# A change to a kernel

A Trainium2 kernel in raw Bass. Each change is traced through the code before it is run; then its result is given, and at the end why.

## The inputs

From the reference program:

~~~python
kernel_name = 'mk_early_fusion_d1_tok_img768_r4_edd465'
~~~

The reference program's inputs, by name, type and shape:

~~~text
x: float32 [32, 112, 112, 3]
txt: float32 [32, 32, 192]
L0_tok_gamma: float32 [3840]
L0_tok_beta: float32 [3840]
L0_tok_W: float32 [3840, 192]
L0_tok_b: float32 [192]
L0_attn_w_qkv: float32 [576, 192]
L0_attn_w_proj: float32 [192, 192]
L0_attn_b_proj: float32 [192]
L0_ffn_ln1_g: float32 [192]
L0_ffn_ln1_b: float32 [192]
L0_ffn_qkv_w: float32 [576, 192]
L0_ffn_proj_w: float32 [192, 192]
L0_ffn_proj_b: float32 [192]
L0_ffn_ln2_g: float32 [192]
L0_ffn_ln2_b: float32 [192]
L0_ffn_gate_w: float32 [8, 192]
L0_ffn_gate_b: float32 [8]
L0_ffn_w1: float32 [8, 768, 192]
L0_ffn_b1: float32 [8, 768]
L0_ffn_w2: float32 [8, 192, 768]
L0_ffn_b2: float32 [8, 192]
~~~

## The kernel

This version passes the check below. Parts that the changes do not touch are left out, as marked.

~~~python
from contextlib import ExitStack
import concourse.bass as bass
from concourse import mybir
ALU = mybir.AluOpType
ACT = mybir.ActivationFunctionType
AX = mybir.AxisListType
F32 = mybir.dt.float32
F16 = mybir.dt.float16
U32 = mybir.dt.uint32
I32 = mybir.dt.int32
IMAGES = 32
SIDE = 7
PATCHES = SIDE * SIDE
TEXT = 32
SEQ = PATCHES + TEXT
DIM = 192
KC = 96
CHUNKS = DIM // KC
HEADS = 12
HEAD = DIM // HEADS
ROWS = 4
GROUPS = HEADS // ROWS
SLOT = 32
PATCH = 16
CHANNELS = 3
CENTER = PATCH * PATCH * CHANNELS
HALO = 4 * PATCH * CHANNELS
FEATURES = CENTER + HALO
SHIFTS = 5
COPIED = SHIFTS * CENTER
CENTER_CHUNKS = CENTER // KC
FEATURE_CHUNKS = FEATURES // KC
PAIR = 2 * PATCHES
PAIRS = IMAGES // 2
BN = 6
EXPERTS = 8
TOP = 2
HIDDEN = 768
HIDDEN_CHUNKS = HIDDEN // 128
TOKENS = IMAGES * SEQ
TILE = 128
REGION = TOKENS + TILE
TILES = (TOP * TOKENS + EXPERTS * (TILE - 1)) // TILE
ROW = DIM + 2
NOWHERE = 1 << 20
LOGIT_AT, RANK_AT, MAX_AT = 200, 216, 224
BLOCKS = 2
ARRIVAL = (0, 3, 1, 4, 2)
BEHIND = PAIRS - 3 * BLOCKS
MOVE_BEHIND = BEHIND + 2
EARLY = IMAGES - 4
ATTN_LOADS = 16 * (3 * BLOCKS + 1)
EPS = 1e-5
CONSTS = 6
ROUTE_LOADS = 8
SLOTS = 4
W1_SIZE = 2 * CHUNKS * HIDDEN
W2_SIZE = 2 * HIDDEN_CHUNKS * DIM
LISTED = TILES + 1
A_SCALE = 16.0
MAX_SCALE = 4096.0
AV = 2 * HEAD + 1
W_SCALE = 256.0
PRODUCTS = ((0, 0), (0, 1), (1, 0))
HALVES = 2
PER_HALF = HIDDEN_CHUNKS // HALVES
COMBINE = 8
def build(nc, t):
    with ExitStack() as ctx:
        def sb(name, shape, dt=F32):
            return ctx.enter_context(nc.sbuf_tensor(name, shape, dt))
        def sem(name):
            return ctx.enter_context(nc.semaphore(name))
        stream = sb("stream", [SEQ, IMAGES, DIM])
# ... lines 75 to 107 left out
        with ExitStack() as embedding:
            def tmp(name, shape):
                return embedding.enter_context(nc.sbuf_tensor(name, shape, F32))
# ... lines 111 to 116 left out
            with nc.sbuf_tensor("w_scaled", [KC, SHIFTS, CENTER_CHUNKS, DIM], F32) as w_scaled:
# ... lines 118 to 127 left out
        with ExitStack() as attention:
            def tmp(name, shape, dt=F32):
                return attention.enter_context(nc.sbuf_tensor(name, shape, dt))
# ... lines 131 to 200 left out
        got = sb("got", [SEQ, 2, TOP, COMBINE, DIM])
        ps_s = ctx.enter_context(nc.psum_tensor("ps_s", [128, ROWS, 512], F32))
        ps_q = ctx.enter_context(nc.psum_tensor("ps_q", [128, 512], F32))
        ps_a = ctx.enter_context(nc.psum_tensor("ps_a", [128, 512], F32))
        ps_o = ctx.enter_context(nc.psum_tensor("ps_o", [128, 512], F32))
        ps_v = ctx.enter_context(nc.psum_tensor("ps_v", [128, 512], F32))
        consts = sem("consts")
        ident_zero = sem("ident_zero")
        mpad_zero = sem("mpad_zero")
        small_in = sem("small_in")
        w_in = sem("w_in")
        shift_in = [sem(f"shift_in{s}") for s in range(SHIFTS)]
        whole_scaled = sem("whole_scaled")
        finishing = sem("finishing")
        pix_in = [sem(f"pix_in{p}") for p in range(2)]
        pixT_in = [sem(f"pixT_in{p}") for p in range(2)]
        pix_used = sem("pix_used")
        attn_in = sem("attn_in")
        text_in = sem("text_in")
        scaled = sem("scaled")
        scaled_pool = sem("scaled_pool")
        folded = sem("folded")
        offset_step = sem("offset_step")
        sums_ps = sem("sums_ps")
        sums_out = sem("sums_out")
        emb_ps = sem("emb_ps")
        emb_raw = sem("emb_raw")
        dve_step = sem("dve_step")
        var_ready = sem("var_ready")
# ... lines 230 to 246 left out
        w_lo_ready = sem("w_lo_ready")
# ... lines 248 to 265 left out
        res_done = sem("res_done")
# ... lines 267 to 310 left out
        y_ps = sem("y_ps")
        y_added = sem("y_added")
        ys_ready = sem("ys_ready")
        ticked = sem("ticked")
        ys_out = [sem(f"ys_out{u}") for u in range(SLOTS)]
        got_in = [sem(f"got_in{p}") for p in range(2)]
        summed = sem("summed")
        summing = sem("summing")
        out_done = sem("out_done")
        block = ctx.enter_context(nc.Block())
        def pipeline(eng, step, lags, split=None):
            first, last = lags + lags % 2, IMAGES - 2
            for n in range(first):
                step(n, n % 2, n)
            begin = first // 2
            if split:
                with eng.Fori(begin, begin + EXPERTS) as pair:
                    step(pair * 2, 0, None)
                    split(pair - begin)
                    step(pair * 2 + 1, 1, None)
                begin += EXPERTS
            with eng.Fori(begin, last // 2) as pair:
                step(pair * 2, 0, None)
                step(pair * 2 + 1, 1, None)
            for n in range(last, IMAGES + lags):
                step(n, n % 2, n)
        def tiles(eng, step, table=None, most=()):
            each = len(most)
            bounded = "the tables hold experts below EXPERTS, and rows of their regions or of the padding"
            def body(quad, known):
                values = ()
                if each:
                    loaded = nc.values_load_multi_w_load_instructions(
                        table[0:1, bass.ds(quad * (SLOTS * each), (SLOTS + 1) * each)], engines=(eng.engine,),
                        min_val=0, max_val=max(most), skip_runtime_bounds_check_because=bounded)[1]
                    values = [x if most[i % each] == max(most) else
                              nc.s_assert_within(x, 0, most[i % each],
                                                 skip_runtime_bounds_check_because=bounded)
                              for i, x in enumerate(loaded)]
                for u in range(SLOTS):
                    step(quad * SLOTS + u, u, quad, None if known is None else known * SLOTS + u,
                         values[u * each:(u + 2) * each])
            body(0, 0)
            with eng.Fori(1, TILES // SLOTS - 1) as quad:
                body(quad, None)
            body(TILES // SLOTS - 1, TILES // SLOTS - 1)
        def runs(known, lag):
            return known is None or 0 <= known - lag < IMAGES
        def lag_of(block):
            return (3, 5)[block]
        by_tile = stream[0:PATCHES].rearrange("s (k i) d -> s k i d", i=2)
        def move(eng, k, second, moved, count=1):
            eng.wait_ge(emb_done, k + count)
            eng.dma_start(by_tile[:, bass.ds(k, count), second, :],
                          raw[second * PATCHES:(second + 1) * PATCHES, bass.ds(k, count), :]).then_inc(moved, 16)
        @block.sync
        def _(sp):
            sp.dma_start(gain[:, :], t["gain"]).then_inc(small_in, 16)
            sp.dma_start(shift[:, :], t["shift"]).then_inc(small_in, 16)
            sp.dma_start(b_row[:, :], t["tok_b"]).then_inc(small_in, 16)
            sp.dma_start(w_halo[:, :, :], t["w_halo"]).then_inc(w_in, 16)
            for s in ARRIVAL:
                sp.dma_start(w_center[:, s], t["w_center"][:, s]).then_inc(shift_in[s], 16)
            def load(k, p, known):
                if known is None or known >= 2:
                    sp.wait_ge(pix_used, k - 1)
                    sp.wait_ge(emb_ps, k - 1)
                sp.dma_start(pix[:, p, :], t["pix"][k]).then_inc(pix_in[p], 16)
                sp.dma_start(pixT[:, p, :, :], t["pixT"][k]).then_inc(pixT_in[p], 16)
# ... lines 380 to 393 left out
            for p in range(2):
                sp.wait_ge(emb_moved[p], 16 * (PAIRS - MOVE_BEHIND))
                sp.wait_ge(moved_late[p], 16 * MOVE_BEHIND // 2)
            sp.wait_ge(w_lo_ready, 3 * BLOCKS)
            def load_expert(e):
                sp.dma_start(w1_whole[:, :, :], t["e1"][e]).then_inc(whole_in, 16)
                sp.dma_start(w2_whole[:, :, :], t["e2"][e]).then_inc(whole_in, 16)
# ... lines 401 to 413 left out
            for p in range(2):
                sp.wait_ge(scattered[p], 16 * TOP * IMAGES // 2)
            sp.wait_ge(tables, 5)
            def fetch(j, u, quad, known, row):
                if known is None or known >= SLOTS:
                    sp.wait_ge(ys_out[u], quad * 16)
                sp.dma_start(picked[:, u, :], t["routed"][bass.ds(row[0], TILE), :]).then_inc(picked_in[u], 16)
            tiles(sp, fetch, row_i, (EXPERTS * REGION,))
            for u in range(SLOTS):
                sp.wait_ge(ys_out[u], 16 * TILES // SLOTS)
            for c in range(IMAGES // COMBINE):
                if c >= 2:
                    sp.wait_ge(summed, c - 1)
                for k in range(TOP):
                    sp.dma_start(got[:, c % 2, k], t["results"][k * TOKENS:(k + 1) * TOKENS, :]
                                 .rearrange("(b s) d -> s b d", s=SEQ)[:, c * COMBINE:(c + 1) * COMBINE, :])\
                        .then_inc(got_in[c % 2], 16)
            for c in range(IMAGES // COMBINE):
                sp.wait_ge(summed, c + 1)
                sp.dma_start(t["out"][c * COMBINE:(c + 1) * COMBINE].rearrange("b s d -> s b d"),
                             stream[:, c * COMBINE:(c + 1) * COMBINE, :]).then_inc(out_done, 16)
            sp.wait_ge(out_done, 16 * (IMAGES // COMBINE))
        @block.gpsimd
        def _(pool):
            nc.gpsimd.memset(ident[:, :], 0.0).then_inc(ident_zero, 1)
            nc.gpsimd.memset(ones[:, :], 1.0).then_inc(consts, 1)
            nc.gpsimd.memset(half[:, :], -0.5).then_inc(consts, 1)
            nc.gpsimd.memset(tick[:, :], 0.0).then_inc(ticked, 1)
            nc.gpsimd.memset(minus_one[:, :], -1.0).then_inc(consts, 1)
            nc.gpsimd.memset(eps[:, :], EPS).then_inc(consts, 1)
            pool.wait_ge(ident_zero, 1)
            nc.gpsimd.affine_select(out=ident[:, :], in_=ident[:, :], compare_op=ALU.not_equal, fill=1.0,
                                    base=0, pattern=[[-1, 128]], channel_multiplier=1).then_inc(consts, 1)
            nc.gpsimd.memset(mpad[:, :, :, :, :], 0.0).then_inc(mpad_zero, 1)
            nc.gpsimd.memset(values[:, :, :, HEAD:HEAD + 1], A_SCALE).then_inc(mpad_zero, 1)
            pool.wait_ge(small_in, 48)
            for s in (3, 4):
                pool.wait_ge(shift_in[s], 16)
                nc.gpsimd.tensor_tensor(w_scaled[:, s], w_center[:, s],
                                        gain[:, s * CENTER_CHUNKS:(s + 1) * CENTER_CHUNKS].unsqueeze(2)
                                        .to_broadcast([KC, CENTER_CHUNKS, DIM]), ALU.mult).then_inc(scaled_pool, 1)
            pool.wait_ge(scaled_pool, 2)
            nc.gpsimd.tensor_tensor(w_scaled[:, 3], w_scaled[:, 3], w_scaled[:, 4], ALU.add).then_inc(scaled_pool, 1)
            pool.wait_ge(w_in, 16)
            n = SHIFTS * CENTER_CHUNKS
            nc.gpsimd.tensor_tensor(w_fold[:, CENTER_CHUNKS:, :], w_halo[:, :, :],
                                    gain[:, n:n + 2].unsqueeze(2).to_broadcast([KC, 2, DIM]), ALU.mult)\
                .then_inc(scaled_pool, 1)
            pool.wait_ge(folded, 1)
            n = SHIFTS * CENTER_CHUNKS
            nc.gpsimd.tensor_tensor(w_halo[:, :, :], w_halo[:, :, :],
                                    shift[:, n:n + 2].unsqueeze(2).to_broadcast([KC, 2, DIM]), ALU.mult)\
                .then_inc(offset_step, 1)
            for s in range(SHIFTS):
                nc.gpsimd.tensor_tensor(w_center[:, s], w_center[:, s],
                                        shift[:, s * CENTER_CHUNKS:(s + 1) * CENTER_CHUNKS].unsqueeze(2)
                                        .to_broadcast([KC, CENTER_CHUNKS, DIM]), ALU.mult).then_inc(offset_step, 1)
            for i, (to, of) in enumerate(((0, 1), (2, 3), (0, 4), (0, 2))):
                pool.wait_ge(offset_step, 1 + SHIFTS + i)
                nc.gpsimd.tensor_tensor(w_center[:, to], w_center[:, to], w_center[:, of], ALU.add)\
                    .then_inc(offset_step, 1)
            beta, total = w_center[:, 0], w_center[:, 1]
            rest = CENTER_CHUNKS // 2
            for i, (beta_by, total_of, total_by) in enumerate((
                    (beta[:, rest:], w_fold[:, 0:rest], w_fold[:, rest:CENTER_CHUNKS]),
                    (beta[:, 2:4], total[:, 0:2], total[:, 2:4]),
                    (w_halo[:, :], total[:, 0:2], w_fold[:, CENTER_CHUNKS:]),
                    (beta[:, 1:2], total[:, 0:1], total[:, 1:2]))):
                pool.wait_ge(offset_step, 5 + SHIFTS + 2 * i)
                n = total_of.shape[1]
                nc.gpsimd.tensor_tensor(beta[:, 0:n], beta[:, 0:n], beta_by, ALU.add).then_inc(offset_step, 1)
                nc.gpsimd.tensor_tensor(total[:, 0:n], total_of, total_by, ALU.add).then_inc(offset_step, 1)
            def root_of_half(half_):
                at = slice(half_ * PAIRS // 2, (half_ + 1) * PAIRS // 2)
                pool.wait_ge(var_ready, half_ + 1)
                nc.gpsimd.tensor_tensor(stat[:, 7, at], stat[:, 6, at], half[0:PAIR, at], ALU.pow).then_inc(rstd_ready, 1)
            root_of_half(0)
            for b in range(BLOCKS):
                for i, (whole, parts) in enumerate(((w_qk, w_qk16), (w_v, w_v16), (w_p, w_p16))):
                    pool.wait_ge(w_hi_ready, 3 * b + i + 1)
                    nc.gpsimd.tensor_tensor(parts[:, b, 1], whole[:, b], parts[:, b, 0], ALU.subtract)\
                        .then_inc(w_lo_ready, 1)
            root_of_half(1)
            nc.gpsimd.memset(seen[:, :, :], 0.0).then_inc(consts, 1)
            tt = nc.gpsimd.tensor_tensor
            def then(instruction, count):
                instruction.then_inc(pool_step, 1)
                pool.wait_ge(pool_step, count)
            def norm(i, p, known):
                if known is None or known >= 2:
                    pool.wait_ge(xn_ready, i - 1)
                pool.wait_ge(stats_ready, i + 1)
                then(tt(veps[:, p], mv_x[:, p, 1:2], eps[0:SEQ, :], ALU.add), 3 * i + 1)
                then(tt(rstd[:, p], veps[:, p], half[0:SEQ, 0:1], ALU.pow), 3 * i + 2)
                then(tt(veps[:, p], mv_x[:, p, 0:1], rstd[:, p], ALU.mult), 3 * i + 3)
                tt(nmr[:, p], veps[:, p], minus_one[0:SEQ, :], ALU.mult).then_inc(norm_ready, 1)
            def low_part(block, i, p):
                pool.wait_ge(p_ready, i + block * IMAGES + 1)
                tt(p_lo[:, p], probs[:, :, :, :], p_hi[:, p], ALU.subtract).then_inc(p_lo_ready, 1)
            def step(n, p, known):
                if runs(known, 1):
                    low_part(0, n - 1, 1 - p)
                if runs(known, -1):
                    norm(n + 1, 1 - p, None if known is None else known + 1)
# ... lines 518 to 520 left out
            for first, last in ((0, EARLY), (EARLY, IMAGES)):
                pool.wait_ge(mv2_ready, last)
                n = slice(first, last)
                mean, var = mv2[:, n, 0], mv2[:, n, 1]
# ... lines 525 to 533 left out
            def root(i, p):
                pool.wait_ge(stats_t, i + IMAGES + 1)
                tt(veps_t[:, p], mv_t[:, p, 1:2], eps[0:SEQ, :], ALU.add).then_inc(root_t, 1)
                pool.wait_ge(root_t, 4 * i + 1)
                tt(rstd_s[:, p], veps_t[:, p], half[0:SEQ, 0:1], ALU.pow).then_inc(root_t, 1)
                pool.wait_ge(root_t, 4 * i + 2)
                tt(mr_s[:, p], mv_t[:, p, 0:1], rstd_s[:, p], ALU.mult).then_inc(root_t, 1)
                pool.wait_ge(root_t, 4 * i + 3)
            def keep(i, p):
                tt(nmr_t[:, i], mr_s[:, p], minus_one[0:SEQ, :], ALU.mult)
                tt(rstd_t[:, i], rstd_s[:, p], ones[0:SEQ, 0:1], ALU.mult).then_inc(kept, 1)
                tt(stream[:, i, :], stream[:, i, :], inner[:, i, :], ALU.add).then_inc(res_done, 1)
            def step(n, p, known):
                if runs(known, 1):
                    low_part(1, n - 1, 1 - p)
                if runs(known, 2):
                    root(n - 2, p)
                if runs(known, 5):
                    pool.wait_ge(slots_ready, n - 4)
                    pool.wait_ge(rows_filled, n - 4)
                if runs(known, 2):
                    tt(nmr_s[:, p], mr_s[:, p], minus_one[0:SEQ, :], ALU.mult).then_inc(root_t, 1)
                    keep(n - 2, p)
                if runs(known, 5):
                    for k in range(TOP):
                        nc.gpsimd.indirect_dma_start(
                            out=t["routed"], out_offset=bass.IndirectOffsetOnAxis(ap=slot[:, 1 - p, k:k + 1], axis=0),
                            in_=rows[:, 1 - p, k, :], in_offset=None).then_inc(scattered[1 - p], 16)
            pipeline(pool, step, 5)
            def send(j, u, quad, known, _):
                pool.wait_ge(ys_ready, j + 1)
                pool.wait_ge(ticked, j + 1)
                tt(tick[:, :], minus_one[0:1, :], eps[0:1, :], ALU.mult).then_inc(ticked, 1)
                nc.gpsimd.indirect_dma_start(
                    out=t["results"],
                    out_offset=bass.IndirectOffsetOnAxis(ap=picked[:, u, DIM + 1:DIM + 2].bitcast(U32), axis=0),
                    in_=ys[:, u, :], in_offset=None, bounds_check=TOP * TOKENS - 1, oob_is_err=False)\
                    .then_inc(ys_out[u], 16)
            tiles(pool, send)
        @block.scalar
        def _(act):
            act.dma_start(stream[PATCHES:SEQ, :, :], t["txt"]).then_inc(text_in, 16)
            act.dma_start(slot_rows[:, :], t["slot_rows"]).then_inc(attn_in, 16)
            act.wait_ge(folded, 1)
            for b in range(BLOCKS):
                act.dma_start(w_qk[:, b], t["qk"][b]).then_inc(attn_in, 16)
                act.dma_start(w_v[:, b], t["v"][b]).then_inc(attn_in, 16)
                act.dma_start(w_p[:, b], t["p"][b]).then_inc(attn_in, 16)
            def stage(k, p):
                act.wait_ge(emb_ps, k + 1)
                nc.scalar.copy(raw[:, k, :], (ps_q, ps_a)[p][0:PAIR, 0:DIM]).then_inc(emb_raw, 1)
# ... lines 585 to 589 left out
            nc.scalar.copy(bias_all[:, :], ps_v[0:PAIR, DIM:2 * DIM]).then_inc(sums_out, 1)
            act.wait_ge(attn_in, ATTN_LOADS)
            weights = [(b, whole, parts) for b in range(BLOCKS)
                       for whole, parts in ((w_qk, w_qk16), (w_v, w_v16), (w_p, w_p16))]
# ... lines 594 to 603 left out
            def normalize(block, i, p):
                if block == 0:
                    act.wait_ge(norm_ready, i + 1)
                    nc.scalar.activation(xn[:, p], stream[:, i, :], ACT.Identity,
                                         bias=nmr[:, p], scale=rstd[:, p]).then_inc(xn_ready, 1)
                    return
                nc.scalar.activation(xn[:, p], stream[:, i, :], ACT.Identity,
                                     bias=nmr2_b[:, i], scale=scale2_b[:, i]).then_inc(xn_ready, 1)
                nc.scalar.activation(inner[:, i, :], stream[:, i, :], ACT.Identity,
                                     bias=nmr_b[:, i], scale=rstd_b[:, i]).then_inc(inner_ready, 1)
            def step(block, n, p, known):
                base = block * IMAGES
                if block and known == lag_of(block):
                    act.wait_ge(norms_ready, 2)
                if runs(known, 0):
                    act.wait_ge(aT_ps, n + base + 1)
                    src = ps_a[0:KC, 0:CHUNKS * SEQ].rearrange("k (c s) -> k c s", c=CHUNKS)
                    if block == 0:
                        nc.scalar.copy(aT[:, p, 0], src).then_inc(aT_hi_ready, 1)
                    else:
                        for c in range(CHUNKS):
                            last = nc.scalar.activation(a32[:, c], src[:, c], ACT.Identity,
                                                        bias=affine[:, 0, 1, c:c + 1], scale=affine[:, 0, 0, c:c + 1])
                        last.then_inc(a32_ready, 1)
                if runs(known, 1):
                    act.wait_ge(st_ps, n + base)
                    scores = ps_s[0:SEQ, :, 0:GROUPS * SEQ].rearrange("k r (g q) -> k r g q", g=GROUPS)
                    nc.scalar.activation(p_hi[:, 1 - p], scores, ACT.Exp, scale=HEAD ** -0.5 / A_SCALE ** 2)
                if runs(known, 2):
                    act.wait_ge(oT_ps, n + base - 1)
                    nc.scalar.copy(oT[0:KC, 0], ps_o[0:KC, 0:CHUNKS * SEQ].rearrange("k (c s) -> k c s", c=CHUNKS))\
                        .then_inc(oT_hi_ready, 1)
                if runs(known, 1):
                    if known is None or known + base >= 2:
                        act.wait_ge(p_lo_ready, n + base - 1)
                    nc.scalar.activation(probs[:, :, :, :], scores, ACT.Exp, scale=HEAD ** -0.5 / A_SCALE ** 2)\
                        .then_inc(p_ready, 1)
                if runs(known, 0):
                    act.wait_ge(qk_ps, n + base + 1)
                    nc.scalar.copy(hi[:, p], ps_q[:, 0:2 * GROUPS * SEQ]
                                   .rearrange("k (a g s) -> k a g s", a=2, g=GROUPS)).then_inc(qk_ready, 1)
                if runs(known, -1):
                    normalize(block, n + 1, 1 - p)
                if block and runs(known, 4):
                    act.wait_ge(gap_ready, n - 3)
                    nc.scalar.activation(egap[:, p], gap[:, p], ACT.Exp).then_inc(egap_ready, 1)
                if block and runs(known, 3):
                    act.wait_ge(tT_ps, n - 2)
                    src = ps_a[0:KC, 0:CHUNKS * SEQ].rearrange("k (c s) -> k c s", c=CHUNKS)
                    for c in range(CHUNKS):
                        last = nc.scalar.activation(tT[0:KC, c], src[:, c], ACT.Identity,
                                                    bias=affine[:, 1, 1, c:c + 1], scale=affine[:, 1, 0, c:c + 1])
                    last.then_inc(tT_ready, 1)
                if block and runs(known, 4):
                    i = n - 4
                    if known is None or known >= 6:
                        act.wait_ge(scattered[p], 16 * (i - p))
                    act.wait_ge(kept, i + 1)
                    for k in range(TOP):
                        last = nc.scalar.activation(rows[:, p, k, 0:DIM], inner[:, i, :], ACT.Identity,
                                                    bias=nmr_t[:, i], scale=rstd_t[:, i])
                    last.then_inc(rows_filled, 1)
                if block and runs(known, 2):
                    i = n - 2
                    act.wait_ge(root_t, 4 * i + 4)
                    nc.scalar.activation(xh[:, p], inner[:, i, :], ACT.Identity,
                                         bias=nmr_s[:, p], scale=rstd_s[:, p]).then_inc(xh_ready, 1)
            def split(e):
                act.wait_ge(whole_in, e * 32 + 32)
                nc.scalar.activation(w1_parts[:, e, 0], w1_whole[:, :, :], ACT.Copy, scale=W_SCALE)
                nc.scalar.activation(w2_parts[:, e, 0], w2_whole[:, :, :], ACT.Copy, scale=W_SCALE).then_inc(hi_ready, 1)
# ... lines 675 to 682 left out
            def activate(j, p, known):
                for half in range(HALVES):
                    if known is None or known >= 2:
                        act.wait_ge(h_ready, j * HALVES + (half + 1 - 2 * HALVES))
                    act.wait_ge(h_ps, j * HALVES + (half + 1))
                    nc.scalar.activation(h32[:, p, half], ps_s[:, 2 * p + half, 0:PER_HALF * TILE]
                                         .rearrange("h (c n) -> h c n", c=PER_HALF),
                                         ACT.Gelu, scale=1 / W_SCALE).then_inc(h32_ready, 1)
                    if known is None or known >= 2:
                        act.wait_ge(y_ps, j - 1)
                    act.wait_ge(h32_ready, j * HALVES + (half + 1))
                    nc.scalar.copy(hs[:, p, 0, half], h32[:, p, half]).then_inc(h_hi_ready, 1)
            def weigh(j, u, quad, known):
                if known is None or known >= SLOTS:
                    act.wait_ge(ys_out[u], quad * 16)
                act.wait_ge(picked_in[u], quad * 16 + 16)
                act.wait_ge(y_added, j + 1)
                nc.scalar.activation(ys[:, u, :], y[:, u % 2], ACT.Copy, scale=picked[:, u, DIM:DIM + 1])\
                    .then_inc(ys_ready, 1)
            def step(j, u, quad, known, _):
                if known is None or known + 1 < TILES:
                    activate(j + 1, (u + 1) % 2, None if known is None else known + 1)
                weigh(j, u, quad, known)
# ... lines 706 to 708 left out
        def _(dve):
            steps = [0]
            def then(instruction):
                instruction.then_inc(dve_step, 1)
                steps[0] += 1
                dve.wait_ge(dve_step, steps[0])
# ... lines 715 to 732 left out
            def statistics(k, p, base, known):
# ... lines 734 to 749 left out
                nc.vector.bn_aggr(mv_k[:, p, 2], bn_e[:, p, :]).then_inc(dve_step, 1)
            def factors(at):
                (m_c, v_c), (m_h, v_h), (m_e, v_e) = ((mv[:, at, j, 0], mv[:, at, j, 1]) for j in range(3))
                d_h, d_e, d, nmean, var = (stat[:, j, at] for j in range(5))
# ... lines 754 to 767 left out
                then(nc.vector.tensor_tensor(var, var, d, ALU.subtract))
                nc.vector.tensor_scalar(stat[:, 6, at], var, 1e-3, None, ALU.add).then_inc(var_ready, 1)
            def finish(first, count):
                for k in [first + i for i in range(count)]:
                    dve.wait_ge(emb_raw, k + 1)
                    nc.vector.scalar_tensor_tensor(out=raw[:, k, :], in0=colsum[:, :], scalar=stat[:, 3:4, k],
                                                   in1=raw[:, k, :], op0=ALU.mult, op1=ALU.add).then_inc(finishing, 1)
                for k in [first + i for i in range(count)]:
                    dve.wait_ge(finishing, k + 1)
                    nc.vector.scalar_tensor_tensor(out=raw[:, k, :], in0=raw[:, k, :], scalar=stat[:, 7:8, k],
                                                   in1=bias_all[:, :], op0=ALU.mult, op1=ALU.add).then_inc(emb_done, 1)
# ... lines 779 to 822 left out
            def place_rows(i, p, known):
                dve.wait_ge(rank_read, i + 1)
                nc.vector.tensor_tensor(placed[:, p], mask[:, p], place[:, p].unsqueeze(1)
                                        .to_broadcast([SEQ, TOP, EXPERTS]), ALU.mult).then_inc(place_step, 1)
                dve.wait_ge(egap_ready, i + 1)
                nc.vector.tensor_scalar(esum[:, p], egap[:, p], 1.0, None, ALU.add).then_inc(place_step, 1)
# ... lines 829 to 832 left out
                dve.wait_ge(place_step, 4 * i + 2)
                nc.vector.reciprocal(rows[:, p, 0, DIM:DIM + 1], esum[:, p]).then_inc(place_step, 1)
                dve.wait_ge(place_step, 4 * i + 4)
                nc.vector.tensor_tensor(rows[:, p, 1, DIM:DIM + 1], rows[:, p, 0, DIM:DIM + 1], egap[:, p], ALU.mult)\
                    .then_inc(slot_step, 1)
                nc.vector.tensor_copy(rows[:, p, :, DIM + 1].bitcast(U32), dest[:, :]).then_inc(slot_step, 1)
                nc.vector.tensor_copy(slot[:, p], slot_f[:, p]).then_inc(slot_step, 1)
                dve.wait_ge(slot_step, 3 * i + 3)
                nc.vector.tensor_scalar(dest[:, :], dest[:, :], float(SEQ), None, ALU.add).then_inc(slots_ready, 1)
            for p in range(2):
                dve.wait_ge(emb_moved[p], 16 * (PAIRS - MOVE_BEHIND))
            dve.wait_ge(text_in, 16)
            dve.wait_ge(mpad_zero, 5)
            dve.wait_ge(consts, CONSTS)
            dve.wait_ge(route_in, 16 * ROUTE_LOADS)
            def step(block, n, p, known):
# ... lines 849 to 878 left out
                if block == 0 and runs(known, -1):
                    nc.vector.bn_stats(bn_x[:, 1 - p, :], stream[:, n + 1, :]).then_inc(bn_done, 1)
                    dve.wait_ge(bn_done, n + 2)
                if block == 0 and runs(known, 3):
# ... lines 883 to 909 left out
                if runs(known, 0):
                    dve.wait_ge(s_ps, n + base + 1)
                    nc.vector.tensor_reduce(mpad[:, p, :, :, HEAD].rearrange("q g r -> q r g"),
                                            ps_s[0:SEQ, :, 0:GROUPS * SEQ].rearrange("q r (g k) -> q r g k", g=GROUPS),
                                            AX.X, ALU.max, negate=True).then_inc(max_ready, 1)
                    dve.wait_ge(parts_ready, n + base + 1)
                    nc.vector.tensor_scalar(k_low[:, p], k_low[:, p], slot_rows[:, 1:2], slot_rows[:, 2:3],
# ... lines 917 to 919 left out
                if runs(known, 2):
                    nc.vector.bn_stats(bn_t[:, p, :], (stream, inner)[block][:, n - 2, :]).then_inc(bn_t_done, 1)
                    dve.wait_ge(bn_t_done, n + base - 1)
                    if block == 0 and (known is None or known >= 4):
# ... lines 924 to 954 left out
            def split(e):
                dve.wait_ge(hi_ready, e + 1)
                for whole, parts in ((w1_whole, w1_parts), (w2_whole, w2_parts)):
                    last = nc.vector.scalar_tensor_tensor(out=parts[:, e, 1], in0=whole[:, :, :], scalar=W_SCALE,
                                                          in1=parts[:, e, 0], op0=ALU.mult, op1=ALU.subtract)
                last.then_inc(lo_ready, 1)
            for b in range(BLOCKS):
                if b == 0:
                    nc.vector.bn_stats(bn_x[:, 0, :], stream[:, 0, :]).then_inc(bn_done, 1)
                    dve.wait_ge(bn_done, 1)
                    nc.vector.bn_aggr(mv_x[:, 0, :], bn_x[:, 0, :]).then_inc(stats_ready, 1)
                pipeline(dve, lambda n, p, known: step(b, n, p, known), lag_of(b), None if b else split)
            count = [0]
            def then(instruction):
                count[0] += 1
                instruction.then_inc(table_step, 1)
                dve.wait_ge(table_step, count[0])
# ... lines 972 to 1002 left out
            for part in range(2):
                last = nc.vector.memset(xs[KC:KC + 1, :, part, :, :], 1.0 - part).then_inc(xs_ones, 1)
            def rows_in(j, p, known):
                dve.wait_ge(x_ps, j + 1)
                for c in range(CHUNKS):
                    last = nc.vector.tensor_scalar(x32[:, p, c], (ps_a, ps_v)[p][0:KC, c * TILE:(c + 1) * TILE],
                                                   affine[:, 1, 0, c:c + 1], affine[:, 1, 1, c:c + 1],
                                                   ALU.mult, ALU.add)
                last.then_inc(x32_ready, 1)
                if known is None or known >= 2:
                    dve.wait_ge(h_ps, j * HALVES + (HALVES - 2 * HALVES))
                dve.wait_ge(x32_ready, j + 1)
                nc.vector.tensor_copy(xs[0:KC, p, 0], x32[:, p]).then_inc(x_hi_ready, 1)
                dve.wait_ge(x_hi_ready, j + 1)
                nc.vector.tensor_tensor(xs[0:KC, p, 1], x32[:, p], xs[0:KC, p, 0], ALU.subtract).then_inc(x_ready, 1)
            def hidden_low(j, p, half):
                dve.wait_ge(h_hi_ready, j * HALVES + (half + 1))
                nc.vector.tensor_tensor(hs[:, p, 1, half], h32[:, p, half], hs[:, p, 0, half], ALU.subtract)\
                    .then_inc(h_ready, 1)
            def add_bias(j, p, known, expert):
                if known is None or known >= 2:
                    dve.wait_ge(ys_ready, j - 1)
                dve.wait_ge(y_ps, j + 1)
                nc.vector.scalar_tensor_tensor(out=y[:, p], in0=(ps_q, ps_o)[p][:, 0:DIM], scalar=1 / W_SCALE,
                                               in1=b2[:, expert, :], op0=ALU.mult, op1=ALU.add).then_inc(y_added, 1)
            def step(j, u, quad, known, expert):
                p = u % 2
                if known is None or known + 1 < TILES:
                    hidden_low(j + 1, 1 - p, 0)
                if known is None or known + 2 < TILES:
                    rows_in(j + 2, p, None if known is None else known + 2)
                if known is None or known + 1 < TILES:
                    hidden_low(j + 1, 1 - p, 1)
                add_bias(j, p, known, expert[0])
            dve.wait_ge(tables, 5)
            dve.wait_ge(b2_in, 16)
            rows_in(0, 0, 0)
            hidden_low(0, 0, 0)
            rows_in(1, 1, 1)
            hidden_low(0, 0, 1)
            tiles(dve, step, expert_i, (EXPERTS - 1,))
            dve.wait_ge(res_done, IMAGES)
            for c in range(IMAGES // COMBINE):
                dve.wait_ge(got_in[c % 2], 32 * (c // 2 + 1))
                to = stream[:, c * COMBINE:(c + 1) * COMBINE, :]
                nc.vector.tensor_tensor(to, to, got[:, c % 2, 0], ALU.add).then_inc(summing, 1)
                dve.wait_ge(summing, c + 1)
                nc.vector.tensor_tensor(to, to, got[:, c % 2, 1], ALU.add).then_inc(summed, 1)
        @block.tensor
        def _(pe):
            pe.wait_ge(small_in, 48)
            pe.wait_ge(consts, 5)
            def embed(k, p, known):
                pe.wait_ge(pixT_in[p], 8 * (k - p) + 16)
                if known is None or known >= 2:
                    pe.wait_ge(emb_raw, k - 1)
                for c in range(FEATURE_CHUNKS):
                    last = pe.matmul((ps_q, ps_a)[p][0:PAIR, 0:DIM], pixT[:, p, c, :], w_fold[:, c, :],
                                     start=(c == 0), stop=(c == FEATURE_CHUNKS - 1))
                last.then_inc(emb_ps, 1)
# ... lines 1063 to 1065 left out
            with pe.Fori(1, BEHIND // 2) as pair:
                embed(pair * 2, 0, None)
                embed(pair * 2 + 1, 1, None)
            pe.wait_ge(offset_step, 5 + SHIFTS + 8)
            pe.matmul(ps_v[0:PAIR, 0:DIM], ones[0:KC, 0:PAIR], w_center[:, 1, 0, :], start=True, stop=True)
            pe.matmul(ps_v[0:PAIR, DIM:2 * DIM], ones[0:KC, 0:PAIR], w_center[:, 0, 0, :], start=True, stop=False)
            pe.matmul(ps_v[0:PAIR, DIM:2 * DIM], ones[0:1, 0:PAIR], b_row[:, :], start=False, stop=True)\
                .then_inc(sums_ps, 1)
            with pe.Fori(BEHIND // 2, PAIRS // 2) as pair:
                embed(pair * 2, 0, None)
                embed(pair * 2 + 1, 1, None)
            pe.wait_ge(attn_in, ATTN_LOADS)
            pe.wait_ge(emb_raw, PAIRS)
            pe.wait_ge(sums_out, 2)
            pe.wait_ge(mpad_zero, 5)
            def heads():
                for g in range(GROUPS):
                    for r in range(ROWS):
                        yield g, r
            parts = [(w, x, c) for c in range(CHUNKS) for w in range(2) for x in range(2 - w)]
            def step(block, n, p, known):
# ... lines 1087 to 1097 left out
                        last = pe.transpose(ps_a[0:KC, c * SEQ:(c + 1) * SEQ], xn[:, p, c * KC:(c + 1) * KC],
                                            ident[0:SEQ, 0:SEQ])
                    last.then_inc(aT_ps, 1)
                if runs(known, 1):
                    pe.wait_ge(qm_ready, n + base)
                    for g, r in heads():
                        rows_ = slice(SLOT * r, SLOT * (r + 1))
                        pe.matmul(ps_s[0:SEQ, r, g * SEQ:(g + 1) * SEQ], hi[rows_, q, 1, g, :],
                                  q_both[rows_, q, g, :], start=True, stop=False)
                        last = pe.matmul(ps_s[0:SEQ, r, g * SEQ:(g + 1) * SEQ], k_low[rows_, q, g, :],
                                         qm[rows_, q, g, :], start=False, stop=True)
                    last.then_inc(st_ps, 1)
                if runs(known, 2):
                    pe.wait_ge(o_ready, n + base - 1)
                    if known is None or known + base >= 3:
                        pe.wait_ge(att_done, n + base - 2)
                    for c in range(CHUNKS):
# ... lines 1115 to 1197 left out
                if block and runs(known, 4):
# ... lines 1199 to 1204 left out
                        pe.wait_ge(seen_ready, i)
                    rank = ps_a[0:SEQ, RANK_AT:RANK_AT + EXPERTS]
                    pe.matmul(rank, before[:, :], hits[:, p], start=True, stop=False)
                    pe.matmul(rank, ones[0:SEQ, 0:SEQ], seen[:, p], start=False, stop=True).then_inc(rank_ps, 1)
            pe.wait_ge(route_in, 16 * ROUTE_LOADS)
            pe.wait_ge(consts, CONSTS)
            for b in range(BLOCKS):
                pe.wait_ge(w_lo_ready, 3 * BLOCKS)
                pipeline(pe, lambda n, p, known: step(b, n, p, known), lag_of(b))
            pe.wait_ge(seen_ready, IMAGES)
            pe.matmul(ps_v[0:1, 0:EXPERTS], ones[0:SEQ, 0:1], seen[:, 0], start=True, stop=True).then_inc(total_ps, 1)
            def rows_in(j, u, quad, known):
                p = u % 2
                if known is None or known >= 2:
                    pe.wait_ge(x32_ready, j - 1)
                pe.wait_ge(picked_in[u], quad * 16 + 16)
                for c in range(CHUNKS):
                    last = pe.transpose((ps_a, ps_v)[p][0:KC, c * TILE:(c + 1) * TILE],
                                        picked[:, u, c * KC:(c + 1) * KC], ident[:, :])
                last.then_inc(x_ps, 1)
# ... lines 1225 to 1251 left out
            def step(j, u, quad, known, first):
                if known is None or known + 1 < TILES:
                    up(j + 1, (u + 1) % 2, None if known is None else known + 1, first[2])
                if known is None or known + 2 < TILES:
                    v = (u + 2) % SLOTS
                    rows_in(j + 2, v, quad + (u + 2) // SLOTS, None if known is None else known + 2)
                down(j, u % 2, known, first[1])
# ... lines 1259 to 1265 left out
def _inputs(inputs):
    import numpy as np
    f = np.float32
    x = np.asarray(inputs["x"])
    side = x.shape[1]
    framed = np.zeros((IMAGES, side + 2, side + 2, CHANNELS), x.dtype)
    framed[:, 1:-1, 1:-1] = x
    r = PATCH
    rows = {}
    tokens = []
    for i in range(SIDE):
        for j in range(SIDE):
            win = framed[:, r * i:r * i + r + 2, r * j:r * j + r + 2]
            tokens.append(np.concatenate([win[:, 1:-1, 1:-1].reshape(IMAGES, -1), win[:, 0, 1:-1].reshape(IMAGES, -1),
                                          win[:, -1, 1:-1].reshape(IMAGES, -1), win[:, 1:-1, 0].reshape(IMAGES, -1),
# ... lines 1281 to 1283 left out
    def by_source(a):
        a = a.reshape(r, r, SHIFTS, CHANNELS, -1)
        n = a.shape[-1]
        own = np.zeros((SHIFTS, r, r, CHANNELS, n), a.dtype)
        own[0] = a[:, :, 0]
        own[1][:, :-1] = a[:, 1:, 1]
        own[2][:, 1:] = a[:, :-1, 2]
        own[3][:-1] = a[1:, :, 3]
        own[4][1:] = a[:-1, :, 4]
        halo = np.concatenate([x.reshape(-1, n) for x in (a[0, :, 3], a[-1, :, 4], a[:, 0, 1], a[:, -1, 2])])
        return (own.reshape(SHIFTS, CENTER_CHUNKS, KC, n).transpose(2, 0, 1, 3), halo.reshape(2, KC, n).transpose(1, 0, 2))
    w_center, w_halo = by_source(np.asarray(inputs["L0_tok_W"]))
    def per_feature(a):
        own, halo = by_source(np.asarray(a).reshape(-1, 1))
        return np.concatenate([own.reshape(KC, -1), halo.reshape(KC, -1)], axis=1)
    def chunked(w):
        return w.reshape(-1, KC, w.shape[-1]).transpose(1, 0, 2)
    def attention(w_qkv, w_proj, b_proj):
        w = np.asarray(w_qkv)
        qk = np.zeros((DIM, 2, GROUPS, ROWS, SLOT), w.dtype)
        for copy in range(SLOT // HEAD):
            qk[..., copy * HEAD:(copy + 1) * HEAD] = w[0:2 * DIM].T.reshape(DIM, 2, GROUPS, ROWS, HEAD)
        p = np.zeros((KC + 1, CHUNKS, DIM), w.dtype)
        p[0:KC] = chunked(np.asarray(w_proj).T)
        p[KC, 0] = np.asarray(b_proj)
        return qk.reshape(CHUNKS, KC, 2, GROUPS, 128).transpose(1, 0, 2, 3, 4), chunked(w[2 * DIM:].T), p
# ... lines 1310 to 1317 left out
    def with_bias(w, b):
        out = np.zeros((*w.shape[:-2], KC + 1, CHUNKS, w.shape[-1]), w.dtype)
        out[..., 0:KC, :, :] = w.reshape(*w.shape[:-2], CHUNKS, KC, w.shape[-1]).swapaxes(-3, -2)
        out[..., KC, 0, :] = b
        return out
# ... lines 1323 to 1341 left out
def kernel(**inputs):
# ... lines 1343 to 1346 left out
    tensors = {name: nc.dram_tensor("in_" + name, a.shape, mybir.dt.from_np(a.dtype), kind="ExternalInput").ap()
               for name, a in arrays.items()}
    tensors["out"] = nc.dram_tensor("out", (IMAGES, SEQ, DIM), F32, kind="ExternalOutput").ap()
    tensors["routed"] = nc.dram_tensor("routed", (EXPERTS * REGION + TILE, ROW), F32, kind="Internal").ap()
    tensors["results"] = nc.dram_tensor("results", (TOP * TOKENS, DIM), F32, kind="Internal").ap()
# ... lines 1352 to 1355 left out
~~~

## The check

Each version is built for the chip and then run in the instruction-level simulator with its race detector on. The run must end, and the outputs must be finite and agree with the reference within bounds. A version can fail by a data race, a semaphore race, a deadlock, NaN or inf, wrong values, a read of memory that it has not written, or a refusal by the build. The simulator fills memory that was never written with NaN and refuses most reads of bytes that still belong to an earlier tile.

## Change 1, to the kernel above

~~~diff
--- before.py
+++ after.py
@@ -61,10 +61,10 @@
 MAX_SCALE = 4096.0
 AV = 2 * HEAD + 1
 W_SCALE = 256.0
-PRODUCTS = ((0, 0), (0, 1), (1, 0))
 HALVES = 2
 PER_HALF = HIDDEN_CHUNKS // HALVES
 COMBINE = 8
+DVE_SHARE = 6
 def build(nc, t):
     with ExitStack() as ctx:
         def sb(name, shape, dt=F32):
@@ -208,7 +208,7 @@
         ident_zero = sem("ident_zero")
         mpad_zero = sem("mpad_zero")
         small_in = sem("small_in")
-        w_in = sem("w_in")
+        halo_in = sem("halo_in")
         shift_in = [sem(f"shift_in{s}") for s in range(SHIFTS)]
         whole_scaled = sem("whole_scaled")
         finishing = sem("finishing")
@@ -217,7 +217,6 @@
         pix_used = sem("pix_used")
         attn_in = sem("attn_in")
         text_in = sem("text_in")
-        scaled = sem("scaled")
         scaled_pool = sem("scaled_pool")
         folded = sem("folded")
         offset_step = sem("offset_step")
@@ -314,8 +313,10 @@
         ticked = sem("ticked")
         ys_out = [sem(f"ys_out{u}") for u in range(SLOTS)]
         got_in = [sem(f"got_in{p}") for p in range(2)]
-        summed = sem("summed")
-        summing = sem("summing")
+        summed_dve = sem("summed_dve")
+        summed_pool = sem("summed_pool")
+        summing_dve = sem("summing_dve")
+        summing_pool = sem("summing_pool")
         out_done = sem("out_done")
         block = ctx.enter_context(nc.Block())
         def pipeline(eng, step, lags, split=None):
@@ -358,6 +359,14 @@
             return known is None or 0 <= known - lag < IMAGES
         def lag_of(block):
             return (3, 5)[block]
+        def combine(eng, engine, share, summing, summed):
+            eng.wait_ge(res_done, IMAGES)
+            for c in range(IMAGES // COMBINE):
+                eng.wait_ge(got_in[c % 2], 16 * TOP * (c // 2 + 1))
+                to = stream[:, c * COMBINE + share.start:c * COMBINE + share.stop, :]
+                engine.tensor_tensor(to, to, got[:, c % 2, 0, share], ALU.add).then_inc(summing, 1)
+                eng.wait_ge(summing, c + 1)
+                engine.tensor_tensor(to, to, got[:, c % 2, 1, share], ALU.add).then_inc(summed, 1)
         by_tile = stream[0:PATCHES].rearrange("s (k i) d -> s k i d", i=2)
         def move(eng, k, second, moved, count=1):
             eng.wait_ge(emb_done, k + count)
@@ -368,7 +377,7 @@
             sp.dma_start(gain[:, :], t["gain"]).then_inc(small_in, 16)
             sp.dma_start(shift[:, :], t["shift"]).then_inc(small_in, 16)
             sp.dma_start(b_row[:, :], t["tok_b"]).then_inc(small_in, 16)
-            sp.dma_start(w_halo[:, :, :], t["w_halo"]).then_inc(w_in, 16)
+            sp.dma_start(w_halo[:, :, :], t["w_halo"]).then_inc(halo_in, 16)
             for s in ARRIVAL:
                 sp.dma_start(w_center[:, s], t["w_center"][:, s]).then_inc(shift_in[s], 16)
             def load(k, p, known):
@@ -423,13 +432,15 @@
                 sp.wait_ge(ys_out[u], 16 * TILES // SLOTS)
             for c in range(IMAGES // COMBINE):
                 if c >= 2:
-                    sp.wait_ge(summed, c - 1)
+                    sp.wait_ge(summed_dve, c - 1)
+                    sp.wait_ge(summed_pool, c - 1)
                 for k in range(TOP):
                     sp.dma_start(got[:, c % 2, k], t["results"][k * TOKENS:(k + 1) * TOKENS, :]
                                  .rearrange("(b s) d -> s b d", s=SEQ)[:, c * COMBINE:(c + 1) * COMBINE, :])\
                         .then_inc(got_in[c % 2], 16)
             for c in range(IMAGES // COMBINE):
-                sp.wait_ge(summed, c + 1)
+                sp.wait_ge(summed_dve, c + 1)
+                sp.wait_ge(summed_pool, c + 1)
                 sp.dma_start(t["out"][c * COMBINE:(c + 1) * COMBINE].rearrange("b s d -> s b d"),
                              stream[:, c * COMBINE:(c + 1) * COMBINE, :]).then_inc(out_done, 16)
             sp.wait_ge(out_done, 16 * (IMAGES // COMBINE))
@@ -454,13 +465,12 @@
                                         .to_broadcast([KC, CENTER_CHUNKS, DIM]), ALU.mult).then_inc(scaled_pool, 1)
             pool.wait_ge(scaled_pool, 2)
             nc.gpsimd.tensor_tensor(w_scaled[:, 3], w_scaled[:, 3], w_scaled[:, 4], ALU.add).then_inc(scaled_pool, 1)
-            pool.wait_ge(w_in, 16)
+            pool.wait_ge(halo_in, 16)
             n = SHIFTS * CENTER_CHUNKS
             nc.gpsimd.tensor_tensor(w_fold[:, CENTER_CHUNKS:, :], w_halo[:, :, :],
                                     gain[:, n:n + 2].unsqueeze(2).to_broadcast([KC, 2, DIM]), ALU.mult)\
                 .then_inc(scaled_pool, 1)
             pool.wait_ge(folded, 1)
-            n = SHIFTS * CENTER_CHUNKS
             nc.gpsimd.tensor_tensor(w_halo[:, :, :], w_halo[:, :, :],
                                     shift[:, n:n + 2].unsqueeze(2).to_broadcast([KC, 2, DIM]), ALU.mult)\
                 .then_inc(offset_step, 1)
@@ -483,17 +493,17 @@
                 n = total_of.shape[1]
                 nc.gpsimd.tensor_tensor(beta[:, 0:n], beta[:, 0:n], beta_by, ALU.add).then_inc(offset_step, 1)
                 nc.gpsimd.tensor_tensor(total[:, 0:n], total_of, total_by, ALU.add).then_inc(offset_step, 1)
-            def root_of_half(half_):
-                at = slice(half_ * PAIRS // 2, (half_ + 1) * PAIRS // 2)
-                pool.wait_ge(var_ready, half_ + 1)
+            def reciprocal_root(part):
+                at = slice(part * PAIRS // 2, (part + 1) * PAIRS // 2)
+                pool.wait_ge(var_ready, part + 1)
                 nc.gpsimd.tensor_tensor(stat[:, 7, at], stat[:, 6, at], half[0:PAIR, at], ALU.pow).then_inc(rstd_ready, 1)
-            root_of_half(0)
+            reciprocal_root(0)
             for b in range(BLOCKS):
                 for i, (whole, parts) in enumerate(((w_qk, w_qk16), (w_v, w_v16), (w_p, w_p16))):
                     pool.wait_ge(w_hi_ready, 3 * b + i + 1)
                     nc.gpsimd.tensor_tensor(parts[:, b, 1], whole[:, b], parts[:, b, 0], ALU.subtract)\
                         .then_inc(w_lo_ready, 1)
-            root_of_half(1)
+            reciprocal_root(1)
             nc.gpsimd.memset(seen[:, :, :], 0.0).then_inc(consts, 1)
             tt = nc.gpsimd.tensor_tensor
             def then(instruction, count):
@@ -570,6 +580,7 @@
                     in_=ys[:, u, :], in_offset=None, bounds_check=TOP * TOKENS - 1, oob_is_err=False)\
                     .then_inc(ys_out[u], 16)
             tiles(pool, send)
+            combine(pool, nc.gpsimd, slice(DVE_SHARE, COMBINE), summing_pool, summed_pool)
         @block.scalar
         def _(act):
             act.dma_start(stream[PATCHES:SEQ, :, :], t["txt"]).then_inc(text_in, 16)
@@ -1041,13 +1052,7 @@
             rows_in(1, 1, 1)
             hidden_low(0, 0, 1)
             tiles(dve, step, expert_i, (EXPERTS - 1,))
-            dve.wait_ge(res_done, IMAGES)
-            for c in range(IMAGES // COMBINE):
-                dve.wait_ge(got_in[c % 2], 32 * (c // 2 + 1))
-                to = stream[:, c * COMBINE:(c + 1) * COMBINE, :]
-                nc.vector.tensor_tensor(to, to, got[:, c % 2, 0], ALU.add).then_inc(summing, 1)
-                dve.wait_ge(summing, c + 1)
-                nc.vector.tensor_tensor(to, to, got[:, c % 2, 1], ALU.add).then_inc(summed, 1)
+            combine(dve, nc.vector, slice(0, DVE_SHARE), summing_dve, summed_dve)
         @block.tensor
         def _(pe):
             pe.wait_ge(small_in, 48)
@@ -1074,7 +1079,6 @@
             with pe.Fori(BEHIND // 2, PAIRS // 2) as pair:
                 embed(pair * 2, 0, None)
                 embed(pair * 2 + 1, 1, None)
-            pe.wait_ge(attn_in, ATTN_LOADS)
             pe.wait_ge(emb_raw, PAIRS)
             pe.wait_ge(sums_out, 2)
             pe.wait_ge(mpad_zero, 5)
@@ -1101,11 +1105,11 @@
                 if runs(known, 1):
                     pe.wait_ge(qm_ready, n + base)
                     for g, r in heads():
-                        rows_ = slice(SLOT * r, SLOT * (r + 1))
-                        pe.matmul(ps_s[0:SEQ, r, g * SEQ:(g + 1) * SEQ], hi[rows_, q, 1, g, :],
-                                  q_both[rows_, q, g, :], start=True, stop=False)
-                        last = pe.matmul(ps_s[0:SEQ, r, g * SEQ:(g + 1) * SEQ], k_low[rows_, q, g, :],
-                                         qm[rows_, q, g, :], start=False, stop=True)
+                        of_head = slice(SLOT * r, SLOT * (r + 1))
+                        pe.matmul(ps_s[0:SEQ, r, g * SEQ:(g + 1) * SEQ], hi[of_head, q, 1, g, :],
+                                  q_both[of_head, q, g, :], start=True, stop=False)
+                        last = pe.matmul(ps_s[0:SEQ, r, g * SEQ:(g + 1) * SEQ], k_low[of_head, q, g, :],
+                                         qm[of_head, q, g, :], start=False, stop=True)
                     last.then_inc(st_ps, 1)
                 if runs(known, 2):
                     pe.wait_ge(o_ready, n + base - 1)
@@ -1208,8 +1212,8 @@
                     pe.matmul(rank, ones[0:SEQ, 0:SEQ], seen[:, p], start=False, stop=True).then_inc(rank_ps, 1)
             pe.wait_ge(route_in, 16 * ROUTE_LOADS)
             pe.wait_ge(consts, CONSTS)
+            pe.wait_ge(w_lo_ready, 3 * BLOCKS)
             for b in range(BLOCKS):
-                pe.wait_ge(w_lo_ready, 3 * BLOCKS)
                 pipeline(pe, lambda n, p, known: step(b, n, p, known), lag_of(b))
             pe.wait_ge(seen_ready, IMAGES)
             pe.matmul(ps_v[0:1, 0:EXPERTS], ones[0:SEQ, 0:1], seen[:, 0], start=True, stop=True).then_inc(total_ps, 1)
@@ -1271,7 +1275,6 @@
     framed = np.zeros((IMAGES, side + 2, side + 2, CHANNELS), x.dtype)
     framed[:, 1:-1, 1:-1] = x
     r = PATCH
-    rows = {}
     tokens = []
     for i in range(SIDE):
         for j in range(SIDE):
~~~

### Trace

1. Hunks in order.
- Constants: `PRODUCTS` goes and `DVE_SHARE = 6` comes.
- Semaphores: `w_in` becomes `halo_in`, and `scaled` goes. `summed` and `summing` become `summed_dve`, `summed_pool`, `summing_dve`, `summing_pool`.
- New helper `combine(eng, engine, share, summing, summed)`, over `stream`, `got`, `res_done` and `got_in`.
- SP: the `w_halo` load increments `halo_in`. The `got` reload and the `out` store each wait on both summed semaphores.
- Pool: waits on `halo_in`, a duplicate `n =` goes, `root_of_half` is renamed, and a `combine` call on images 6..7 of each chunk follows `tiles(pool, send)`.
- DVE: the final loop becomes `combine` on images 0..5.
- PE: `attn_in` wait removed, `rows_` renamed `of_head`, and the `w_lo_ready` wait hoisted out of the block loop.
- `_inputs`: `rows = {}` removed.

2. Removed names. No printed line of the kernel uses `PRODUCTS`. No printed line increments or waits on `scaled`; the printed Pool scaling uses `scaled_pool`. Lines 715 to 732 and others are left out, so a hidden use cannot be excluded. `rows` in `_inputs` has no printed use either, and its next lines are partly hidden.

3. `halo_in`. Writer: `sp.dma_start(w_halo...).then_inc(halo_in, 16)`. Reader: `pool.wait_ge(halo_in, 16)` before `w_fold[:, CENTER_CHUNKS:, :]` is computed. One DMA gives 16, which is the full count that the Trainium skill's DMA page requires before data counts as landed. Both printed ends are renamed.

4. Duplicate `n`. The first assignment gives n = 5*8 = 40 (CENTER_CHUNKS = 768/96 = 8). Between it and `shift[:, n:n + 2]` only the `w_fold` instruction and a wait stand. The slice is still 40:42, with shape `[96, 2]` broadcast to `[96, 2, 192]`. Later `n = total_of.shape[1]` is its own assignment. The rename to `reciprocal_root(part)` covers both calls, and the body uses `part` where `half_` stood; `half` is still the tensor.

5. Does PE lose an ordering with `attn_in`? ATTN_LOADS = 16*7 = 112: `slot_rows` plus six weight loads. After the removed wait PE only waits (`emb_raw`, `sums_out`, `mpad_zero`, `route_in`, `consts`) before `pe.wait_ge(w_lo_ready, 3 * BLOCKS)`, value 6. Pool increments `w_lo_ready` once for each of six subtractions, each after `w_hi_ready >= 3*b+i+1`. ACT waits `act.wait_ge(attn_in, ATTN_LOADS)` before its list of weight conversions. The subtractions read both `whole` and `parts[:, b, 0]`, so the sixth count implies that loads, high parts and low parts exist. The increments of `w_hi_ready` are in hidden lines, but Pool's wait on it precedes every read as before. Only Pool increments `w_lo_ready` in the printed code, and six is its total, so the wait cannot be met early. The removed wait is implied by the chain.

6. Hoisted wait. In the old loop, b=0 waited for 6 and b=1 waited for 6 again. The semaphore is never lowered in printed code, so the second wait gave nothing new. The single wait now stands before both pipelines.

7. `of_head`. All four operand uses inside the printed loop are renamed together: `hi`, `q_both`, `k_low`, `qm`. A later hidden loop of `step` that relied on the leftover `rows_` would fail in Python; such a loop would need its own slice per head, and the lines are not shown.

8. `combine` shapes. `got` is `[81, 2, 2, 8, 192]`. `got[:, c % 2, 0, share]` is `[81, 6, 192]` on DVE and `[81, 2, 192]` on Pool. For c=0: `to` is `stream[:, 0:6, :]` on DVE and `stream[:, 6:8, :]` on Pool. c=1: 8:14 and 14:16. c=3: 24:30 and 30:32. These cover all 32 images once, with no overlap. All operands are SBUF float32 starting at partition 0, so Pool touches no PSUM, and neither DVE input starts in a different quadrant.

9. `got_in` counts. c=0: SP issues two DMAs, `got_in[0]` = 32, and both engines wait 16*2*1 = 32. c=1: `got_in[1]` = 32. c=2: SP first needs `summed_dve >= 1` and `summed_pool >= 1`, then reloads half 0 and reaches 64; the engines wait for 64. c=3: SP needs both at 2, and half 1 reaches 64. Could the second load's increments fill a first wait of 32? No: both summed counts at 1 mean that both engines passed the wait of 32 and finished reading half 0. Had only one count been required, the other engine would be exposed; both lines are present.

10. Read after write within an engine. The second add reads `to` just written by the first. Each engine waits on its own `summing` at c+1 after c+1 first adds, all in its own order. Those waits close DVE's same-engine hazard, and Pool's too; on Pool each core also keeps its own 16 partitions. The next first add touches other images and the other half of `got`, and half 0 comes back only through `got_in`.

11. Is Pool's write to `stream` ordered against earlier accesses? `keep` in the block-1 pass writes `stream[:, i, :]` and increments `res_done` 32 times in all, and `eng.wait_ge(res_done, IMAGES)` waits for 32. Pool issued those itself before `combine`, so that wait cannot block. ACT's `normalize(1, ...)` reads of `stream` come ahead of the `inner` values that `keep` consumes. Also, `got_in` follows SP's waits on `ys_out`, which follow the whole routing chain. Pool thus has the same predecessors as DVE.

12. `out` store. SP waits for both summed counts at c+1 before reading `stream[:, c*8:(c+1)*8, :]`, so images 6 and 7 are covered. Across c=0..3 the counts end at 4 on each. Each semaphore has a single incrementing engine.

13. Deadlock? SP needs `ys_out[u]` complete; Pool issues every send in `tiles(pool, send)` before `combine`. `send` waits on `ys_ready` and `ticked`, not on SP's `got` loads. DVE ends its tiles before its `combine`. SP at c=2 needs one round from each engine, which needs only loads c=0. No cycle exists.

14. Resources. Semaphores: +2 for the split, -1 for `scaled`, a net of one. The declared region is about 110 lines with a few short lists, so the limit of 256 looks far off. No tensor is added. `got` may reuse space of a closed scope, but its writer SP is unchanged in its waits before the first load.

15. Weighing. No printed line leads to a fault. The riskiest new access is Pool reading `got` and updating `stream[:, 6:8]` while DVE and SP work beside it. It is closed by `eng.wait_ge(got_in[c % 2], 16 * TOP * (c // 2 + 1))` and by SP's `sp.wait_ge(summed_pool, c - 1)` and `sp.wait_ge(summed_pool, c + 1)`. What remains is a hidden use of a removed name. The forecast is that this version passes.

Verdict before the run: it passes the check (chance of passing: 95 in 100).

### Result

The version passed the check.

## Why change 1 passed

A near version failed with a semaphore race:

~~~text
SemaphoreRace: Pool (I-1026) increments semaphore 225:summed from 2 to 3 and is not ordered after SP (I-418)'s wait for it >= 2, which can be met by DVE (I-4019) (incremented it to 2) and also by this update: on hardware the wait may pass after either.
~~~

From that version to this one:

~~~diff
--- before.py
+++ after.py
@@ -314,5 +314,6 @@
         ys_out = [sem(f"ys_out{u}") for u in range(SLOTS)]
         got_in = [sem(f"got_in{p}") for p in range(2)]
-        summed = sem("summed")
+        summed_dve = sem("summed_dve")
+        summed_pool = sem("summed_pool")
         summing_dve = sem("summing_dve")
         summing_pool = sem("summing_pool")
@@ -359,5 +360,5 @@
         def lag_of(block):
             return (3, 5)[block]
-        def combine(eng, engine, share, summing):
+        def combine(eng, engine, share, summing, summed):
             eng.wait_ge(res_done, IMAGES)
             for c in range(IMAGES // COMBINE):
@@ -432,5 +433,6 @@
             for c in range(IMAGES // COMBINE):
                 if c >= 2:
-                    sp.wait_ge(summed, 2 * (c - 1))
+                    sp.wait_ge(summed_dve, c - 1)
+                    sp.wait_ge(summed_pool, c - 1)
                 for k in range(TOP):
                     sp.dma_start(got[:, c % 2, k], t["results"][k * TOKENS:(k + 1) * TOKENS, :]
@@ -438,5 +440,6 @@
                         .then_inc(got_in[c % 2], 16)
             for c in range(IMAGES // COMBINE):
-                sp.wait_ge(summed, 2 * (c + 1))
+                sp.wait_ge(summed_dve, c + 1)
+                sp.wait_ge(summed_pool, c + 1)
                 sp.dma_start(t["out"][c * COMBINE:(c + 1) * COMBINE].rearrange("b s d -> s b d"),
                              stream[:, c * COMBINE:(c + 1) * COMBINE, :]).then_inc(out_done, 16)
@@ -578,5 +581,5 @@
                     .then_inc(ys_out[u], 16)
             tiles(pool, send)
-            combine(pool, nc.gpsimd, slice(DVE_SHARE, COMBINE), summing_pool)
+            combine(pool, nc.gpsimd, slice(DVE_SHARE, COMBINE), summing_pool, summed_pool)
         @block.scalar
         def _(act):
@@ -1050,5 +1053,5 @@
             hidden_low(0, 0, 1)
             tiles(dve, step, expert_i, (EXPERTS - 1,))
-            combine(dve, nc.vector, slice(0, DVE_SHARE), summing_dve)
+            combine(dve, nc.vector, slice(0, DVE_SHARE), summing_dve, summed_dve)
         @block.tensor
         def _(pe):
~~~

The tightest place is the reload of `got`. SP writes half 0 again at c=2, and two engines read that half. The passing version has `sp.wait_ge(summed_dve, c - 1)` and `sp.wait_ge(summed_pool, c - 1)`. Each semaphore has one incrementing engine, so a count of 1 on both means that both engines have finished chunk 0. The store needs c+1 from both in the same way.

The near version let both engines increment one `summed`, and SP waited for `2 * (c - 1)`, which is 2 at c=2. Halves 0 and 1 are loaded without any wait on `summed`. DVE can therefore finish chunks 0 and 1 and bring the count to 2 while Pool has finished neither. The message shows this kind of mix: DVE raised `summed` to 2, and Pool's increment from 2 to 3 is not ordered after SP's wait for 2. Two waits ask for 2, the reload at c=2 and the store at c=0, and the message does not say which one I-418 is. SP reaches that store only after its wait for 4 at c=3, so an increment from 2 to 3 points to the reload.

The deciding rule fits the message: an increment that a wait did not count, and that could also meet it in place of a counted one, must be ordered after the wait, or after the increments that the wait counted. The code shows the harm: SP could overwrite `got` under Pool's read, or store images 14 and 15 before Pool's adds, since three rounds of DVE and one of Pool meet the wait for 4 at c=1. Its effect on a chip was not run.

The trace in hindsight. The forecast was right. Step 9 decided it, with step 12: counts of 32 and 64 on `got_in`, both summed semaphores needed before a reload, and one incrementing engine for each. Step 9 considers dropping one of the two waits, but not the shared counter that failed in the near version. Step 14 is wrong to call the limit of 256 far off: the message numbers `summed` as semaphore 225, with more declared after it, so little room is left. Steps 2, 5 and 7 lean on left-out lines: hidden uses of `PRODUCTS` and `scaled`, the `w_hi_ready` increments, and a leftover `rows_`. The pass settles in the simulator that no removed name was still needed when the kernel was built and that the order without PE's `attn_in` wait suffices.

To carry over. When work that one engine signalled is split between two engines, check that the consumer waits on a separate count for each, or that each increment its wait does not count is ordered after the wait or after the counted increments. A doubled threshold on a shared semaphore can be met by one engine running a chunk ahead.
